# An extra strided product into the four-bank auxiliary PSUM tile, issued once from the input projection of the recurrence

A Trainium2 kernel in Tile, reviewed for correctness before it was run.

## The reference

~~~python
import numpy as np
import jax
import jax.numpy as jnp
def _softmax(x, axis=-1):
    return jax.nn.softmax(x, axis=axis)
def _gelu(x):
    return jax.nn.gelu(x, approximate=True)
def _silu(x):
    return jax.nn.silu(x)
def _sigmoid(x):
    return jax.nn.sigmoid(x)
def _layernorm(x, axis=-1, eps=1e-05):
    m = jnp.mean(x, axis=axis, keepdims=True)
    v = jnp.var(x, axis=axis, keepdims=True)
    return (x - m) / jnp.sqrt(v + eps)
def _scatter_add(tgt, idx, src, axis=0):
    return tgt.at[idx].add(src)
def _segment_sum(src, seg, n):
    return jax.ops.segment_sum(src, seg, n)
kernel_name = 'mk_cond_resid_d4_seqx_r4_c06ce8'
def setup_inputs(seed: int=0):
    np.random.seed(seed)
    _w = jnp.asarray
    def _rec_inputs():
        import jax
        import jax.numpy as jnp
        _rk = jax.random.key(seed)
        x = 4.136e-05 + 0.9999 * jax.random.normal(jax.random.fold_in(_rk, 1), (32, 256, 256), jnp.float32)
        _lenS = 256 - jax.random.randint(jax.random.fold_in(_rk, 7), (32,), 0, max(1, 256 // 4) + 1, jnp.int32)
        _lenS2 = 256 - jax.random.randint(jax.random.fold_in(_rk, 8), (32,), 0, max(1, 256 // 4) + 1, jnp.int32)
        cond_1024 = -0.00608245 + 1.00131 * jax.random.normal(jax.random.fold_in(_rk, 11), (32, 256), jnp.float32)
        return (x, cond_1024)
    x, cond_1024 = _rec_inputs()
    def _L0_cond_setup():
        import jax, jax.numpy as jnp
        import numpy as np
        B, T, D_IN, V_IN, E = (64, 128, 256, 256, 256)
        key = jax.random.key(seed)
        ks = jax.random.split(key, 16)
        s = 0.01
        return {'video': jax.random.normal(ks[0], (B, V_IN), jnp.float32), 'seq': jax.random.normal(ks[1], (B, T, D_IN), jnp.float32), 'W_z': jax.random.normal(ks[2], (D_IN, E), jnp.float32) * s, 'U_z': jax.random.normal(ks[3], (E, E), jnp.float32) * s, 'C_z': jax.random.normal(ks[4], (V_IN, E), jnp.float32) * s, 'b_z': jnp.zeros((E,), jnp.float32), 'W_r': jax.random.normal(ks[5], (D_IN, E), jnp.float32) * s, 'U_r': jax.random.normal(ks[6], (E, E), jnp.float32) * s, 'C_r': jax.random.normal(ks[7], (V_IN, E), jnp.float32) * s, 'b_r': jnp.zeros((E,), jnp.float32), 'W': jax.random.normal(ks[8], (D_IN, E), jnp.float32) * s, 'U': jax.random.normal(ks[9], (E, E), jnp.float32) * s, 'C': jax.random.normal(ks[10], (V_IN, E), jnp.float32) * s, 'b': jnp.zeros((E,), jnp.float32)}
    _L0_cond_all = _L0_cond_setup()
    _L0_cond_in = {k: v for k, v in _L0_cond_all.items() if k in ('W_z', 'U_z', 'C_z', 'b_z', 'W_r', 'U_r', 'C_r', 'b_r', 'W', 'U', 'C', 'b')}
    del _L0_cond_all
    def _L1_cond_setup():
        import jax, jax.numpy as jnp
        import numpy as np
        LATENT = 256
        key = jax.random.key(seed)
        k1, k2, k3, k4 = jax.random.split(key, 4)
        B, T, D = (64, 128, LATENT)
        h_t = jax.random.normal(k1, (B, D), dtype=jnp.float32)
        z = jax.random.normal(k2, (B, T, D), dtype=jnp.float32)
        bound = 1.0 / np.sqrt(2 * D)
        W = jax.random.uniform(k3, (D, 2 * D), minval=-bound, maxval=bound, dtype=jnp.float32)
        b = jax.random.uniform(k4, (D,), minval=-bound, maxval=bound, dtype=jnp.float32)
        alpha = jnp.full((D,), 0.1, dtype=jnp.float32)
        return {'h_t': h_t, 'z': z, 'W': W, 'b': b, 'alpha': alpha}
    _L1_cond_all = _L1_cond_setup()
    _L1_cond_in = {k: v for k, v in _L1_cond_all.items() if k in ('W', 'b', 'alpha')}
    del _L1_cond_all
    def _L2_cond_setup():
        import jax, jax.numpy as jnp
        import numpy as np
        EPS = 1e-08
        key = jax.random.key(seed)
        ks = jax.random.split(key, 8)
        B, S, D, H = (8, 512, 256, 256)
        scale = 1.0 / np.sqrt(D)
        return {'input_seq': jax.random.normal(ks[0], (B, S, D), dtype=jnp.float32), 'initial_hidden': jax.random.normal(ks[1], (B, H), dtype=jnp.float32), 'W_f': jax.random.normal(ks[2], (H, D), dtype=jnp.float32) * scale, 'b_f': jnp.zeros((H,), dtype=jnp.float32), 'W_i': jax.random.normal(ks[3], (H, D), dtype=jnp.float32) * scale, 'b_i': jnp.zeros((H,), dtype=jnp.float32), 'W_h': jax.random.normal(ks[4], (H, D), dtype=jnp.float32) * scale, 'b_h': jnp.zeros((H,), dtype=jnp.float32)}
    _L2_cond_all = _L2_cond_setup()
    _L2_cond_in = {k: v for k, v in _L2_cond_all.items() if k in ('W_f', 'b_f', 'W_i', 'b_i', 'W_h', 'b_h')}
    del _L2_cond_all
    def _L3_cond_setup():
        import jax, jax.numpy as jnp
        import numpy as np
        RANK = 8
        LN_EPS = 1e-05
        key = jax.random.key(seed)
        ks = jax.random.split(key, 8)
        B, T, D = (16, 256, 256)
        A = 256
        I = 256
        OUT = D * RANK * 4
        s = 0.02
        return {'x': jax.random.normal(ks[0], (B, T, D), jnp.float32), 'ada_emb': jax.random.normal(ks[1], (B, A), jnp.float32), 'base_up': jax.random.normal(ks[2], (D, D), jnp.float32) * s, 'base_down': jax.random.normal(ks[3], (D, D), jnp.float32) * s, 'ln_gamma': jnp.ones((A,), jnp.float32), 'ln_beta': jnp.zeros((A,), jnp.float32), 'W1': jax.random.normal(ks[4], (A, I), jnp.float32) / np.sqrt(A), 'bias1': jnp.zeros((I,), jnp.float32), 'W2': jax.random.normal(ks[5], (I, OUT), jnp.float32) / np.sqrt(I), 'bias2': jnp.zeros((OUT,), jnp.float32)}
    _L3_cond_all = _L3_cond_setup()
    _L3_cond_in = {k: v for k, v in _L3_cond_all.items() if k in ('base_up', 'base_down', 'ln_gamma', 'ln_beta', 'W1', 'bias1', 'W2', 'bias2')}
    del _L3_cond_all
    return {'x': x, 'cond_1024': cond_1024, 'L0_cond_W_z': _L0_cond_in['W_z'], 'L0_cond_U_z': _L0_cond_in['U_z'], 'L0_cond_C_z': _L0_cond_in['C_z'], 'L0_cond_b_z': _L0_cond_in['b_z'], 'L0_cond_W_r': _L0_cond_in['W_r'], 'L0_cond_U_r': _L0_cond_in['U_r'], 'L0_cond_C_r': _L0_cond_in['C_r'], 'L0_cond_b_r': _L0_cond_in['b_r'], 'L0_cond_W': _L0_cond_in['W'], 'L0_cond_U': _L0_cond_in['U'], 'L0_cond_C': _L0_cond_in['C'], 'L0_cond_b': _L0_cond_in['b'], 'L1_cond_W': _L1_cond_in['W'], 'L1_cond_b': _L1_cond_in['b'], 'L1_cond_alpha': _L1_cond_in['alpha'], 'L2_cond_W_f': _L2_cond_in['W_f'], 'L2_cond_b_f': _L2_cond_in['b_f'], 'L2_cond_W_i': _L2_cond_in['W_i'], 'L2_cond_b_i': _L2_cond_in['b_i'], 'L2_cond_W_h': _L2_cond_in['W_h'], 'L2_cond_b_h': _L2_cond_in['b_h'], 'L3_cond_base_up': _L3_cond_in['base_up'], 'L3_cond_base_down': _L3_cond_in['base_down'], 'L3_cond_ln_gamma': _L3_cond_in['ln_gamma'], 'L3_cond_ln_beta': _L3_cond_in['ln_beta'], 'L3_cond_W1': _L3_cond_in['W1'], 'L3_cond_bias1': _L3_cond_in['bias1'], 'L3_cond_W2': _L3_cond_in['W2'], 'L3_cond_bias2': _L3_cond_in['bias2']}
def reference(x, cond_1024, L0_cond_W_z, L0_cond_U_z, L0_cond_C_z, L0_cond_b_z, L0_cond_W_r, L0_cond_U_r, L0_cond_C_r, L0_cond_b_r, L0_cond_W, L0_cond_U, L0_cond_C, L0_cond_b, L1_cond_W, L1_cond_b, L1_cond_alpha, L2_cond_W_f, L2_cond_b_f, L2_cond_W_i, L2_cond_b_i, L2_cond_W_h, L2_cond_b_h, L3_cond_base_up, L3_cond_base_down, L3_cond_ln_gamma, L3_cond_ln_beta, L3_cond_W1, L3_cond_bias1, L3_cond_W2, L3_cond_bias2):
    import jax
    import jax.numpy as jnp
    def _L0_cond_ref(video, seq, W_z, U_z, C_z, b_z, W_r, U_r, C_r, b_r, W, U, C, b):
        import jax, jax.numpy as jnp
        import numpy as np
        B, T, D_IN, V_IN, E = (64, 128, 256, 256, 256)
        vz = video @ C_z + b_z
        vr = video @ C_r + b_r
        vh = video @ C + b
        xz = jnp.einsum('btd,de->bte', seq, W_z)
        xr = jnp.einsum('btd,de->bte', seq, W_r)
        xh = jnp.einsum('btd,de->bte', seq, W)
        def step(h, xs):
            xzt, xrt, xht = xs
            z = jax.nn.sigmoid(xzt + h @ U_z + vz)
            r = jax.nn.sigmoid(xrt + h @ U_r + vr)
            hh = jnp.tanh(xht + r * h @ U + vh)
            h_new = (1.0 - z) * h + z * hh
            return (h_new, h_new)
        h0 = jnp.zeros((seq.shape[0], U.shape[0]), seq.dtype)
        xs = (jnp.swapaxes(xz, 0, 1), jnp.swapaxes(xr, 0, 1), jnp.swapaxes(xh, 0, 1))
        _, out_t = jax.lax.scan(step, h0, xs)
        return jnp.swapaxes(out_t, 0, 1)
    def _L1_cond_ref(h_t, z, W, b, alpha):
        import jax, jax.numpy as jnp
        import numpy as np
        LATENT = 256
        D = h_t.shape[-1]
        Wh = W[:, :D]
        Wz = W[:, D:]
        leak = 1.0 - alpha
        def step(h, z_t):
            gate = jax.nn.sigmoid(h @ Wh.T + z_t @ Wz.T + b)
            h_new = jnp.tanh(h * leak + gate * z_t)
            return (h_new, h_new)
        _, hs = jax.lax.scan(step, h_t, jnp.swapaxes(z, 0, 1))
        return jnp.swapaxes(hs, 0, 1)
    def _L2_cond_ref(input_seq, initial_hidden, W_f, b_f, W_i, b_i, W_h, b_h):
        import jax, jax.numpy as jnp
        import numpy as np
        EPS = 1e-08
        forget_gate = jax.nn.sigmoid(jnp.einsum('bsd,hd->bsh', input_seq, W_f) + b_f)
        input_gate = jax.nn.sigmoid(jnp.einsum('bsd,hd->bsh', input_seq, W_i) + b_i)
        gate_sum = forget_gate + input_gate + EPS
        forget_norm = forget_gate / gate_sum
        input_norm = input_gate / gate_sum
        candidate = jnp.einsum('bsd,hd->bsh', input_seq, W_h) + b_h
        new_info = input_norm * candidate
        log_ret = jnp.log(forget_norm + EPS)
        log_cumprod = jnp.cumsum(log_ret, axis=1)
        B, _, H = log_cumprod.shape
        padded = jnp.concatenate([jnp.zeros((B, 1, H), dtype=log_cumprod.dtype), log_cumprod], axis=1)
        scaling = jnp.exp(log_cumprod[:, -1:, :] - padded[:, :-1, :])
        hidden = jnp.cumsum(scaling * new_info, axis=1)
        hidden = hidden + jnp.exp(log_cumprod) * initial_hidden[:, None, :]
        return hidden
    def _L3_cond_ref(x, ada_emb, base_up, base_down, ln_gamma, ln_beta, W1, bias1, W2, bias2):
        import jax, jax.numpy as jnp
        import numpy as np
        RANK = 8
        LN_EPS = 1e-05
        B, T, D = x.shape
        R = RANK
        mu = jnp.mean(ada_emb, axis=-1, keepdims=True)
        var = jnp.mean(jnp.square(ada_emb - mu), axis=-1, keepdims=True)
        c = (ada_emb - mu) / jnp.sqrt(var + LN_EPS) * ln_gamma + ln_beta
        h = jax.nn.gelu(c @ W1 + bias1, approximate=False)
        w = h @ W2 + bias2
        a1, b1, a2, b2 = [t.reshape(B, D, R) for t in jnp.split(w, 4, axis=-1)]
        u = jnp.einsum('btd,bdr->btr', x, a2)
        mid = jnp.einsum('btd,dl->btl', x, base_down) + jnp.einsum('btr,blr->btl', u, b2)
        mid = jax.nn.gelu(mid, approximate=False)
        v = jnp.einsum('blr,btl->btr', b1, mid)
        out = jnp.einsum('btl,kl->btk', mid, base_up) + jnp.einsum('bkr,btr->btk', a1, v)
        return x + out
    x = x + _L0_cond_ref(cond_1024, x, L0_cond_W_z, L0_cond_U_z, L0_cond_C_z, L0_cond_b_z, L0_cond_W_r, L0_cond_U_r, L0_cond_C_r, L0_cond_b_r, L0_cond_W, L0_cond_U, L0_cond_C, L0_cond_b)
    x = x + _L1_cond_ref(cond_1024, x, L1_cond_W, L1_cond_b, L1_cond_alpha)
    x = x + _L2_cond_ref(x, cond_1024, L2_cond_W_f, L2_cond_b_f, L2_cond_W_i, L2_cond_b_i, L2_cond_W_h, L2_cond_b_h)
    x = x + _L3_cond_ref(x, cond_1024, L3_cond_base_up, L3_cond_base_down, L3_cond_ln_gamma, L3_cond_ln_beta, L3_cond_W1, L3_cond_bias1, L3_cond_W2, L3_cond_bias2)
    return x
_drawn_inputs = setup_inputs
def setup_inputs(seed=0):
    import zlib
    import numpy as np
    out = dict(_drawn_inputs(seed))
    spreads = {'L0_cond_b_z': (0.0, 2.0),
     'L0_cond_b_r': (0.0, 2.0),
     'L0_cond_b': (0.0, 0.1),
     'L1_cond_alpha': (0.10000000149011612, 0.6),
     'L2_cond_b_f': (0.0, 2.0),
     'L2_cond_b_i': (0.0, 2.0),
     'L2_cond_b_h': (0.0, 2.0),
     'L3_cond_ln_gamma': (1.0, 0.2),
     'L3_cond_ln_beta': (0.0, 0.1),
     'L3_cond_bias1': (0.0, 0.1),
     'L3_cond_bias2': (0.0, 0.1)}
    factors = {'L0_cond_W_z': 6.018,
     'L0_cond_U_z': 44.35,
     'L0_cond_C_z': 8.0,
     'L0_cond_W_r': 64.0,
     'L0_cond_U_r': 64.0,
     'L0_cond_C_r': 56.228,
     'L1_cond_b': 8.0,
     'L2_cond_W_f': 4.16,
     'L2_cond_W_i': 4.186,
     'L3_cond_base_up': 3.98,
     'L3_cond_base_down': 3.858,
     'L2_cond_W_h': 2.77}
    for name, (base, spread) in spreads.items():
        noise = np.random.default_rng([zlib.crc32(name.encode()), seed]).standard_normal(out[name].shape)
        drawn = base * np.exp(spread * noise) if base else spread * noise
        out[name] = jnp.asarray(drawn.astype(out[name].dtype))
    for name, factor in factors.items():
        out[name] = (out[name] * factor).astype(out[name].dtype)
    return out
~~~

## The kernel before

This version passed the check below.

~~~python
from contextlib import ExitStack
import concourse.bass as bass
import concourse.tile as tile
from concourse import mybir
from concourse.masks import make_identity
from concourse._compat import with_exitstack
FP = mybir.dt.float32
BF = mybir.dt.bfloat16
AF = mybir.ActivationFunctionType
ALU = mybir.AluOpType
AX = mybir.AxisListType
PSUM = bass.MemoryType.PSUM
P = 128
B = 32
T = 256
D = 256
NC = D // P
TB = 8
Q = 4
SQ = P // Q
S = D // Q
NB = T // TB
R = 8
GB = 4
NG = B // GB
CT = 32
CB = 8
NH = T // CT
NW_H = 6
EPS = 1e-8
VECS = ["l1_alpha", "b_f", "b_i", "b_c", "gamma", "beta", "bias1"]
@with_exitstack
def kernel_body(ctx: ExitStack, tc: tile.TileContext, a, out: bass.AP):
    nc = tc.nc
    const = ctx.enter_context(tc.tile_pool(name="const", bufs=1))
    big = ctx.enter_context(tc.tile_pool(name="big", bufs=1))
    def load_w(pool, name):
        w = pool.tile([P, NC, D], FP, name=f"w_{name}", tag=f"w_{name}")
        nc.sync.dma_start(out=w, in_=a[name].rearrange("(k p) e -> p k e", p=P))
        return w
    ident = const.tile([P, P], FP, name="ident")
    make_identity(nc, ident)
    anew = const.tile([P, NC, T], FP, name="anew")
    eps_ln = const.tile([P, 1], FP, name="eps_ln")
    eps_log = const.tile([P, 1], FP, name="eps_log")
    eps_sq = const.tile([P, 1], FP, name="eps_sq")
    condT = const.tile([P, NC, B], FP, name="condT")
    vecs = const.tile([P, len(VECS), NC], FP, name="vecs")
    def flat(x):
        return x.rearrange("p c b -> p (c b)")
    def vec(name, c):
        i = VECS.index(name)
        return vecs[:, i, c : c + 1]
    X2 = big.tile([P, NC, B, T], FP, name="X2")
    hyT = const.tile([P, NC, B], FP, name="hyT")
    dram = ctx.enter_context(tc.tile_pool(name="dram", bufs=1, space=bass.MemoryType.DRAM))
    w_ada = dram.tile([B, R * 4 * D], FP, name="w_ada")
    adapted = [dram.tile([GB, P, 2, NC * D], FP, name=f"adapted_{g}") for g in range(NG)]
    waiting = [dram.tile([P, 3, NC, NW_H, CB * CT], FP, name=f"gates_{q}") for q in range(B // CB)]
    w_f, w_i, w_n = (
        big.tile([P, NC, D], FP, name=f"w_{name}", tag=f"w_{name}")
        for name in ("W_f", "W_i", "W_c")
    )
    gu = ctx.enter_context(tc.tile_pool(name="gate_units", bufs=2))
    def load_gate_weights(w, name):
        nc.sync.dma_start(out=w, in_=a[name].rearrange("(k p) e -> p k e", p=P))
    def gate_product(ps, w, e, k, rows, h0, h1):
        nc.tensor.matmul(
            ps[:, 0 : (h1 - h0) * (rows.stop - rows.start) * CT].rearrange(
                "p (h b t) -> p h b t", h=h1 - h0, t=CT
            ),
            w[:, k, e * P : (e + 1) * P],
            X2[:, k, rows, h0 * CT : h1 * CT].rearrange("p b (h t) -> p h b t", t=CT),
            start=(k == 0),
            stop=(k == NC - 1),
        )
    def gate_unit(h, q, e, banks):
        t = {}
        def multiply(name, w, k):
            gate_product(banks[name], w, e, k, slice(q * CB, (q + 1) * CB), h, h + 1)
        def unit_tile(name):
            t[name] = gu.tile([P, CB * CT], FP, name=f"gate_{name}", tag=f"gate_{name}")
            return t[name]
        def sigmoid(name):
            nc.scalar.activation(
                unit_tile(name), banks[name], AF.Sigmoid, bias=vec("b_" + name, e)
            )
        def add_up():
            nc.vector.tensor_add(unit_tile("s"), t["f"], t["i"])
        def guard():
            nc.vector.scalar_tensor_tensor(
                unit_tile("g"), t["s"], EPS, t["f"], ALU.mult, ALU.add
            )
        def store(name):
            nc.sync.dma_start(out=waiting[q][:, "gsi".index(name), e, h], in_=t[name])
        return multiply, sigmoid, add_up, guard, store
    gi = ctx.enter_context(tc.tile_pool(name="gates_in", bufs=1))
    gated = {}
    def fetch_chunk(g, i, e):
        name = "gsi"[i]
        if e == 0:
            pool, bufs = (gp, 2) if i == 2 and g % 3 else (gi, 1)
            gated[name, g] = pool.tile(
                [P, NC, NH, GB * CT], FP, name=f"in_{name}", tag=f"in_{name}", bufs=bufs
            )
        q, half = divmod(g, CB // GB)
        cols = slice(half * GB * CT, (half + 1) * GB * CT)
        nc.sync.dma_start(out=gated[name, g][:, e, 0:NW_H], in_=waiting[q][:, i, e, :, cols])
    def fetch(g, i):
        for e in range(NC):
            fetch_chunk(g, i, e)
    am = ctx.enter_context(tc.tile_pool(name="matrices", bufs=4))
    matrices = {}
    def load_matrices(row, ms=slice(0, 2)):
        if ms.start == 0:
            matrices[row] = am.tile([P, 2 * NC * D], FP, name="wt", tag="wt").rearrange(
                "p (m c d) -> p m c d", m=2, d=D
            )
        nc.sync.dma_start(
            out=matrices[row][:, ms].rearrange("p m c d -> p m (c d)"),
            in_=adapted[row // GB][row % GB, :, ms],
        )
    with ExitStack() as rec:
        rw = rec.enter_context(tc.tile_pool(name="rec_w", bufs=1))
        xp = rec.enter_context(tc.tile_pool(name="rec_x", bufs=3))
        sp = rec.enter_context(tc.tile_pool(name="rec_s", bufs=6))
        ax = rec.enter_context(tc.tile_pool(name="aux", bufs=2))
        pa = rec.enter_context(tc.tile_pool(name="rec_pa", bufs=2, space=PSUM))
        ahead = ExitStack()
        ph_pool = ahead.enter_context(tc.tile_pool(name="ahead_ps", bufs=1, space=PSUM))
        U0, U1 = 2, 8
        U1_0 = 2
        CH = 256
        NW = R * 4 * D // (Q * CH)
        def four_banks(name):
            return px.tile([P, Q, 512], FP, name=name, tag="px")
        def chunk_tile(name):
            return [
                am.tile([P, Q * CH], FP, name=name, tag="wt").rearrange("p (j n) -> p j n", j=Q)
                for k in range(NC)
            ]
        def weights(name, g):
            w = rw.tile([P, NC, Q, g * S], FP, name=f"w_{name}", tag=f"w_{name}")
            return w, a[name].rearrange("(k p) j n -> p k j n", p=P)
        def load_wq(name, g):
            w, src = weights(name, g)
            nc.sync.dma_start(out=w, in_=src)
            return w
        xTs = {}
        def load_x(i):
            xTs[i] = xp.tile([P, NC, TB, B], FP, name=f"xT_{i}", tag="xT")
            nc.sync.dma_start(out=xTs[i], in_=a["xT"][:, i])
        transfers, products, moves, additions, sigmoids, sums = ({} for _ in range(6))
        def at(when, t, f, *args):
            when.setdefault(t, []).append((f, args))
        v, v2 = (rw.tile([P, Q, CH], FP, name=name) for name in ("v", "v2"))
        part, parts = (rw.tile([P, Q, CH], BF, name=name) for name in ("part", "parts"))
        def cast(dst, src, half):
            hs = slice(2 * half, 2 * half + 2)
            nc.vector.tensor_copy(dst[:, hs], src[:, hs])
        def rest(i, half):
            hs = slice(2 * half, 2 * half + 2)
            nc.vector.scalar_tensor_tensor(
                v2[:, hs], part[:, hs], masks[i], (v2 if i else v)[:, hs], ALU.mult, ALU.add
            )
        with tc.manual_schedule():
            nc.scalar.preload_act_table_set("sqrt_and_others")
            row = rw.tile([P, Q, CH], FP, name="row")
            nc.vector.memset(row, 0.0)
            first = rw.tile([P, B], FP, name="first")
            nc.gpsimd.memset(first, 0.0)
            nc.gpsimd.memset(first[0:1], 1.0)
            nc.gpsimd.memset(eps_ln, 1e-5)
            def load_row(src):
                nc.sync.dma_start(
                    out=row[0:1].rearrange("p j n -> p (j n)"), in_=src.partition_broadcast(1)
                )
            cond = rw.tile([B, D], FP, name="cond")
            nc.sync.dma_start(out=cond, in_=a["cond"])
            nc.sync.dma_start(out=condT, in_=a["condT"].rearrange("(k p) b -> p k b", p=P))
            nc.sync.dma_start(out=vecs, in_=a["vecs"])
            load_row(a["bias_rows"])
            w_c = [w[:, :, 0 : 3 * S] for w in chunk_tile("w_c")]
            for k in range(NC):
                nc.sync.dma_start(
                    out=w_c[k], in_=a["C_rzh"][k * P : (k + 1) * P]
                )
            w_1 = load_w(rw, "W1")
            load_x(0)
            w_x = load_wq("W_rzh", 3)
            w_urz = load_wq("U_rz", 2)
            w_uh = load_wq("U_h", 1)
            w_1z = load_wq("l1_Wz", 1)
            w_1h = load_wq("l1_Wh", 1)
            load_x(1)
            down = load_w(rw, "base_down")
            up = load_w(rw, "base_upT")
            masks = []
            for s in range(1, 3):
                mask = rw.tile([P, 1], FP, name=f"mask_{s}")
                nc.gpsimd.memset(mask, -1.0)
                nc.gpsimd.memset(mask[0 : s * B], 0.0)
                masks.append(mask)
            eye3f = rw.tile([P, B], FP, name="eye3f")
            for s in range(1, 3):
                nc.gpsimd.tensor_add(
                    eye3f,
                    ident[:, 0:B] if s == 1 else eye3f,
                    ident[:, s * B : (s + 1) * B],
                )
            eye3 = rw.tile([P, B], BF, name="eye3")
            nc.gpsimd.tensor_copy(eye3, eye3f)
            mu = rw.tile([B, 1], FP, name="mu")
            nc.vector.tensor_reduce(mu, cond, AX.X, ALU.add)
            nc.vector.tensor_scalar(mu, mu, 1.0 / D, None, ALU.mult)
            xc = rw.tile([B, D], FP, name="xc")
            nc.vector.tensor_scalar(xc, cond, mu, None, ALU.subtract)
            sq = rw.tile([B, D], FP, name="sq")
            nc.vector.tensor_mul(sq, xc, xc)
            var = rw.tile([B, 1], FP, name="var")
            nc.vector.tensor_reduce(var, sq, AX.X, ALU.add)
            sd = rw.tile([B, 1], FP, name="sd")
            nc.scalar.activation(sd, var, AF.Sqrt, bias=eps_ln[:B], scale=1.0 / D)
            nc.scalar.preload_act_table_set("gelu_and_others")
            rs = rw.tile([B, 1], FP, name="rs")
            nc.vector.reciprocal(rs, sd)
            nc.vector.tensor_scalar(xc, xc, rs, None, ALU.mult)
            leak = rw.tile([P, NC], FP, name="leak")
            i = VECS.index("l1_alpha")
            nc.gpsimd.tensor_scalar(leak, vecs[:, i], -1.0, 1.0, ALU.mult, ALU.add)
            def rows_into(ps, j0):
                for s in range(Q):
                    nc.tensor.matmul(
                        ps[s * B : (s + 1) * B],
                        first,
                        row[:, j0 : j0 + 2].rearrange("p j n -> p (j n)"),
                        start=True,
                        stop=False,
                        skip_group_check=True,
                        tile_position=(0, s * B),
                    )
            halves = [ph_pool.tile([P, 512], FP, name=f"pv_{half}") for half in range(2)]
            for half in range(2):
                rows_into(halves[half], 2 * half)
            pt, ph = (ph_pool.tile([P, NC, B], FP, name=name) for name in ("pt", "ph"))
            for k in range(NC):
                if k == 1:
                    for e in range(NC):
                        nc.tensor.transpose(pt[:, e], xc[:, e * P : (e + 1) * P], ident[:B, :B])
                for half, pv in enumerate(halves):
                    hs = slice(2 * half, 2 * half + 2)
                    for s in range(Q):
                        nc.tensor.matmul(
                            pv[s * B : (s + 1) * B].rearrange("p (j n) -> p j n", j=2)[
                                :, :, 0 : 3 * S
                            ],
                            condT[:, k, :],
                            w_c[k][:, hs, :],
                            start=False,
                            stop=False,
                            skip_group_check=True,
                            tile_position=(0, s * B),
                        )
            cT = rw.tile([P, NC, B], FP, name="cT")
            for k in range(NC):
                nc.vector.tensor_scalar(
                    cT[:, k], pt[:, k], vec("gamma", k), vec("beta", k), ALU.mult, ALU.add
                )
            for half, pv in enumerate(halves):
                hs = slice(2 * half, 2 * half + 2)
                nc.vector.tensor_copy(v[:, hs].rearrange("p j n -> p (j n)"), pv)
            cast(part, v, 0)
            cast(part, v, 1)
            rest(0, 0)
            for e in range(NC):
                for k in range(NC):
                    nc.tensor.matmul(
                        ph[:, e],
                        w_1[:, k, e * P : (e + 1) * P],
                        cT[:, k, :],
                        start=(k == 0),
                        stop=(k == NC - 1),
                    )
            for e in range(NC):
                nc.scalar.activation(hyT[:, e, :], ph[:, e], AF.Gelu, bias=vec("bias1", e))
            nc.scalar.preload_act_table_set("sigmoid_and_others")
            ahead.close()
        px = rec.enter_context(tc.tile_pool(name="aux_ps", bufs=1, space=PSUM))
        pg = px.tile([P, 2, CB * CT], FP, name="pg", tag="pg")
        for t, (f, *args) in (
            (1, (rest, 0, 1)),
            (2, (cast, part, v2, 0)),
            (3, (cast, part, v2, 1)),
            (4, (rest, 1, 0)),
            (5, (rest, 1, 1)),
            (6, (cast, parts, v2, 0)),
            (6, (cast, parts, v2, 1)),
        ):
            at(additions, t, f, *args)
        def piece(first, add, *args):
            t = max(first, piece.next)
            at(additions, t, add, *args)
            piece.next = t + 1
            return t
        piece.next = 0
        def ada_weights(n, t):
            c0 = n * Q * CH
            tiles = {}
            def load(k, half):
                if k == half == 0:
                    tiles["w2"] = chunk_tile("w2")
                hs = slice(2 * half, 2 * half + 2)
                at_col = c0 + 2 * half * CH
                nc.sync.dma_start(
                    out=tiles["w2"][k][:, hs],
                    in_=a["W2"][:, k, at_col : at_col + 2 * CH].rearrange(
                        "p (j n) -> p j n", j=2
                    ),
                )
            def load_bias():
                b2 = tiles["b2"] = ax.tile([P, CH], FP, name="b2", tag="b2")
                for j in range(Q):
                    nc.sync.dma_start(
                        out=b2[j * B : (j + 1) * B],
                        in_=a["bias2"][c0 + j * CH : c0 + (j + 1) * CH].partition_broadcast(B),
                    )
            def multiply(k):
                if k == 0:
                    tiles["pw"] = four_banks("pw")[:, 0, 0:CH]
                for j in range(Q):
                    done = nc.tensor.matmul(
                        tiles["pw"][j * B : (j + 1) * B],
                        hyT[:, k, :],
                        tiles["w2"][k][:, j, :],
                        start=(k == 0),
                        stop=(k == NC - 1),
                        skip_group_check=True,
                        tile_position=(0, j * B),
                    )
                return done
            def move():
                wn = tiles["wn"] = ax.tile([P, CH], FP, name="wn", tag="wn")
                nc.scalar.copy(wn, tiles["pw"])
            def add(half):
                wn, hs = tiles["wn"], bass.ts(half, CH // 2)
                return nc.gpsimd.tensor_add(wn[:, hs], wn[:, hs], tiles["b2"][:, hs])
            def store():
                for j in range(Q):
                    nc.sync.dma_start(
                        out=w_ada[:, c0 + j * CH : c0 + (j + 1) * CH],
                        in_=tiles["wn"][j * B : (j + 1) * B],
                    )
            for k in range(NC):
                for half in range(2):
                    at(transfers, t - 5 + 2 * k + half, load, k, half)
            at(transfers, t - 2, load_bias)
            for k in range(NC):
                at(products, t + k, multiply, k)
            at(moves, t + 2, move)
            for half in range(2):
                at(additions, t + 2 + half, add, half)
            at(transfers, t + 4, store)
        A1, B1, A2, B2 = range(4)
        CUTS = [slice(c * D // 5, (c + 1) * D // 5) for c in range(5)]
        wbs = {}
        def ada_rows(g):
            wb = wbs[g] = ax.tile([P, 4, D], FP, name="wb", tag="wb")
            for j in range(GB):
                nc.sync.dma_start(
                    out=wb[j * SQ : j * SQ + R],
                    in_=w_ada[g * GB + j].rearrange("(r s d) -> r s d", s=4, d=D),
                )
        def ada_matrix(g, m, c, t):
            left, right, base = ((A2, B2, down), (B1, A1, up))[m]
            pw = four_banks("pw")[:, :, 0:D]
            ws = {}
            def multiply():
                for j in range(GB):
                    rows = slice(j * SQ, j * SQ + R)
                    nc.tensor.matmul(
                        pw[:, j],
                        wbs[g][rows, left, c * P : (c + 1) * P],
                        wbs[g][rows, right, :],
                        start=True,
                        stop=True,
                        tile_position=(j * SQ, 0),
                    )
            def add(cut):
                if cut.start == 0:
                    ws[g] = ax.tile([P, GB, D], FP, name="wm", tag="wm")
                nc.vector.tensor_add(
                    ws[g][:, :, cut],
                    pw[:, :, cut],
                    base[:, c, cut].unsqueeze(1).to_broadcast([P, GB, cut.stop - cut.start]),
                )
            def store(j):
                nc.sync.dma_start(
                    out=adapted[g][j, :, m, c * D : (c + 1) * D], in_=ws[g][:, j]
                )
            at(products, t, multiply)
            for cut in CUTS:
                done = piece(t + 1, add, cut)
            for j in range(GB):
                at(transfers, done + 1 + j // 2, store, j)
            return done
        t = 5
        for n in range(NW):
            ada_weights(n, t)
            t += 4
        t += 4
        for g in range(NG):
            at(transfers, t - 3 if g == 0 else t - 8, ada_rows, g)
            for m in range(2):
                for c in range(NC):
                    t = 1 + ada_matrix(g, m, c, t)
        for i, (w, name) in enumerate(((w_f, "W_f"), (w_i, "W_i"), (w_n, "W_c"))):
            at(transfers, 26 + 2 * i, load_gate_weights, w, name)
        free = [t for t in range(CT + 3, T) if t not in products]
        free = sorted(free + list(range(T - 24, T - 4, 2)))
        stored = {}
        for h in range(NW_H):
            for q in range(B // CB):
                for e in range(NC):
                    while free[0] < (h + 1) * CT + 3:
                        free.pop(0)
                    multiply, sigmoid, add_up, guard, store = gate_unit(
                        h, q, e, {"f": pg[:, 0], "i": pg[:, 1]}
                    )
                    for name, w in (("f", w_f), ("i", w_i)):
                        for k in range(NC):
                            t = free.pop(0)
                            at(products, t, multiply, name, w, k)
                        at(sigmoids, t, sigmoid, name)
                    at(sums, t + 1, add_up)
                    at(sums, t + 2, guard)
                    for n, name in enumerate("isg"):
                        stored[q] = t + 2 + n // 2 + (n == 2)
                        at(transfers, stored[q], store, name)
        for n, (row, m) in enumerate((row, m) for row in range(GB) for m in range(2)):
            at(transfers, T - 48 + 2 * n, load_matrices, row, slice(m, m + 1))
        for n, (i, e) in enumerate((i, e) for i in (2, 0, 1) for e in range(NC)):
            at(transfers, min(stored[0] + 2 + 2 * n, T), fetch_chunk, 0, i, e)
        assert max(*transfers, *products, *moves, *additions, *sums) <= T
        def due(when, t):
            return [f(*args) for f, args in when.get(t, ())]
        def product(ps, cols, hT, w):
            for k in range(NC):
                for j in range(Q):
                    last = nc.tensor.matmul(
                        ps[j * B : (j + 1) * B, cols],
                        hT[:, k, :],
                        w[:, k, j, :],
                        start=False,
                        stop=False,
                        skip_group_check=True,
                        tile_position=(0, j * B),
                    )
            return last
        def after(later, earlier):
            tc.add_manual_dep(
                later.ins,
                earlier.ins.name,
                mybir.DependencyInfo(mybir.DependencyClass.Sync, mybir.DependencyReason.DATA),
                reason="a wait taken early",
            )
        def begin(tag, cols, steps, t):
            n = cols.stop - cols.start
            left, right = (ident[:, 0:B], v) if t < 8 else (eye3, parts)
            ps = pa.tile([P, 512], FP, name=f"p_{tag}", tag=f"p_{tag}", bufs=2 if tag == "0" else 1)
            for j in range(Q):
                nc.tensor.matmul(
                    ps[j * B : (j + 1) * B, 0 : steps * n].rearrange("p (u n) -> p u n", n=n),
                    left,
                    right[:, j, cols].unsqueeze(1).to_broadcast([P, steps, n]),
                    start=True,
                    stop=False,
                    skip_group_check=True,
                    tile_position=(0, j * B),
                )
            return ps
        def cols_0(t, first, last):
            at = t // 2 % U0 * 3 * S
            return slice(at + first * S, at + (last + 1) * S)
        def cols_1(s):
            u = s if s < U1_0 else (s - U1_0) % U1
            return slice(u * S, (u + 1) * S)
        def step_tile(name):
            return sp.tile([P, NC, B], FP, name=name, tag=name)
        others = [rw.tile([P, S, 2], FP, name=f"other_{i}") for i in range(4)]
        for other in others:
            nc.gpsimd.memset(other, 0.0)
        def pair_tile(name, bufs=3):
            return sp.tile([P, S, 2], FP, name=name, tag=name, bufs=bufs)
        def multiply_add(name, other, pairs, parts=1):
            done = pair_tile(name)
            for part in range(parts):
                ns = bass.ts(part, S // parts)
                nc.vector.tensor_tensor_scan(
                    *(x[:, ns].rearrange("p n u -> p (n u)") for x in (done, other, pairs)), 0.0,
                    ALU.mult, ALU.add,
                )
            return done[:, :, 1]
        def turned(name, src):
            dst = step_tile(name)
            for c in range(NC):
                nc.vector.transpose(dst[:, c], src[:, bass.ts(c, B)])
            return dst
        def by_chunk(x):
            return x.rearrange("p (c b) -> p c b", b=B)
        def by_halves(dst, src, function):
            for c in range(NC):
                nc.scalar.activation(dst[:, bass.ts(c, B)], src[:, bass.ts(c, B)], function)
        def x_of(t):
            return xTs[t // TB][:, :, t % TB, :]
        p_0, p_1, pairs1, h1s = {}, {}, {}, {}
        def project(t):
            if t // 2 % U0 == 0:
                ps = begin("0", slice(0, 3 * S), U0, t)
                for u in range(U0):
                    p_0[t + 2 * u] = ps
            return product(p_0[t], cols_0(t, 0, 2), x_of(t), w_x)
        def begin_1(s, steps):
            ps = begin("1", slice(3 * S, 4 * S), steps, s)
            for u in range(steps):
                p_1[s + u] = ps
        with tc.manual_schedule():
            h1T = condT
            project(0)
            late = None
            def finish_1():
                nonlocal h1T
                s, pre = late
                h1T = h1s[s] = step_tile("h1T")
                nc.scalar.activation(flat(h1T), pre, AF.Tanh)
            def residual(s):
                return nc.gpsimd.tensor_add(
                    X2[:, :, :, s], by_chunk(pairs1.pop(s)[:, :, 0]), h1s.pop(s)
                )
            for t in range(T + 1):
                s, run0, run1 = t - 1, t < T, t >= 1
                due(transfers, t)
                if run0 and t % TB == 0 and t // TB + 2 < NB:
                    load_x(t // TB + 2)
                if run0:
                    keep = pair_tile("keep")
                    z, kept = keep[:, :, 0], keep[:, :, 1]
                    if t > 0:
                        rz_done = product(p_0[t], cols_0(t, 0, 1), hT, w_urz)
                        r = sp.tile([P, S], FP, name="r", tag="r")
                        by_halves(r, p_0[t][:, cols_0(t, 0, 0)], AF.Sigmoid)
                    else:
                        nc.gpsimd.memset(kept, 0.0)
                    z_done = nc.scalar.activation(z, p_0[t][:, cols_0(t, 1, 1)], AF.Sigmoid)
                if late is not None:
                    finish_1()
                    late = None
                due(moves, t)
                due(products, t)
                if run1:
                    if s == 0:
                        begin_1(0, U1_0)
                    done = product(p_1[s], cols_1(s), by_chunk(pairs1[s][:, :, 0]), w_1z)
                    if run0:
                        after(done, z_done)
                rh_done = kept_done = None
                if run0 and t > 0:
                    rh = sp.tile([P, S], FP, name="rh", tag="rh")
                    for c in range(NC):
                        cs = bass.ts(c, B)
                        rh_done = nc.vector.tensor_mul(rh[:, cs], r[:, cs], h[:, cs])
                    rhT = turned("rhT", rh)
                    product(p_0[t], cols_0(t, 2, 2), rhT, w_uh)
                    kept_done = nc.vector.scalar_tensor_tensor(
                        kept, z, 1.0, h, ALU.subtract, ALU.mult, reverse0=True
                    )
                    after(kept_done, rz_done)
                if t >= 3:
                    done = residual(t - 3)
                    if rh_done is not None:
                        after(done, rh_done)
                for done in due(additions, t):
                    if done is not None:
                        after(done, kept_done)
                due(sums, t)
                if run1:
                    product(p_1[s], cols_1(s), h1T, w_1h)
                if run0:
                    other = others[t % 2]
                    by_halves(other[:, :, 1], p_0[t][:, cols_0(t, 2, 2)], AF.Tanh)
                    h = multiply_add("h", other, keep, NC)
                    hT = turned("hT", h)
                    pairs1[t] = pair_tile("pairs1", 6)
                    nc.gpsimd.tensor_add(by_chunk(pairs1[t][:, :, 0]), x_of(t), hT)
                    if t + 1 < T:
                        project(t + 1)
                if run1:
                    gt = sp.tile([P, S], FP, name="gt", tag="gt")
                    nc.scalar.activation(gt, p_1[s][:, cols_1(s)], AF.Sigmoid)
                    for c in range(NC):
                        nc.scalar.activation(
                            by_chunk(pairs1[s][:, :, 1])[:, c], h1T[:, c], AF.Copy,
                            scale=leak[:, c : c + 1],
                        )
                    if t % U1 == U1_0 and run0:
                        begin_1(t, min(U1, T - t))
                    due(sigmoids, t)
                    other = others[2 + t % 2]
                    nc.vector.transpose(other[:, :, 1], gt)
                    late = s, multiply_add("pre", other, pairs1[s])
            finish_1()
            for s in (T - 2, T - 1):
                residual(s)
    nc.gpsimd.memset(anew, 1.0)
    nc.gpsimd.memset(anew[:, :, 0:1], 0.0)
    nc.gpsimd.memset(eps_log, EPS)
    nc.gpsimd.memset(eps_sq, EPS * EPS)
    gp = ctx.enter_context(tc.tile_pool(name="cum_g", bufs=2))
    ap = ctx.enter_context(tc.tile_pool(name="ad", bufs=4))
    pp = ctx.enter_context(tc.tile_pool(name="cum_ps", bufs=2, space=PSUM))
    def group_tile(name, bufs=None, cols=T):
        return gp.tile([P, GB, NC, cols], FP, name=name, tag=name, bufs=bufs)
    fs, ss, ccs, ws, pcs, parts_f = {}, {}, {}, {}, {}, {}
    mids, ys = {}, {}
    LATE = slice(NW_H, NH)
    def late_gates(g, e):
        ps = pp.tile([P, 2, 256], FP, name="ps_g", tag="ps_g")
        for gate, w in enumerate((w_f, w_i)):
            for k in range(NC):
                gate_product(ps[:, gate], w, e, k, slice(g * GB, (g + 1) * GB), NW_H, NH)
        dst = parts_f[g, e] = gu.tile([P, 256], FP, name="gate_f", tag="gate_f")
        nc.scalar.activation(dst, ps[:, 0], AF.Sigmoid, bias=vec("b_f", e))
        nc.scalar.activation(late(g, "i", e), ps[:, 1], AF.Sigmoid, bias=vec("b_i", e))
    def late(g, name, e):
        return gated[name, g][:, e, LATE].rearrange("p h n -> p (h n)")
    def late_sum(g, e):
        return nc.vector.tensor_add(late(g, "s", e), parts_f[g, e], late(g, "i", e))
    def late_guard(g, e):
        return nc.vector.scalar_tensor_tensor(
            late(g, "g", e), late(g, "s", e), EPS, parts_f.pop((g, e)), ALU.mult, ALU.add
        )
    def candidate(g, u):
        r, e = divmod(u, NC)
        b0 = g * GB + r * 2
        ps = pp.tile([P, 512], FP, name="ps_c", tag="ps_c")
        pcs[g, u] = ps.rearrange("p (h n) -> p h n", h=NH)
        for k in range(NC):
            gate_product(ps, w_n, e, k, slice(b0, b0 + 2), 0, NH)
    def weigh(g, u):
        r, e = divmod(u, NC)
        m = gated["i", g][:, e, :, r * 2 * CT : (r + 1) * 2 * CT]
        return nc.vector.scalar_tensor_tensor(
            m, pcs.pop((g, u)), vec("b_c", e), m, ALU.add, ALU.mult
        )
    def logs(g, q):
        if g not in fs:
            fs[g], ss[g] = group_tile("f", 1), group_tile("s", 1)
        for name, dst, eps in (("g", fs[g], eps_sq), ("s", ss[g], eps_log)):
            nc.scalar.activation(
                dst[:, 2 * q : 2 * q + 2].rearrange("p b e (h t) -> p (e h) b t", t=CT),
                gated[name, g].rearrange("p e h (b t) -> p (e h) b t", t=CT)[
                    :, :, 2 * q : 2 * q + 2
                ],
                AF.Ln,
                bias=eps,
            )
    def sum_logs(g, b, e):
        if g not in ccs:
            ccs[g], ws[g] = group_tile("cc", cols=T + 1), group_tile("w")
            nc.gpsimd.memset(ccs[g][:, :, :, 0:1], 0.0)
        return nc.vector.tensor_tensor_scan(
            ccs[g][:, b, e, 1 : T + 1], fs[g][:, b, e], ss[g][:, b, e], 0.0,
            ALU.add, ALU.subtract,
        )
    def exponents(g, b):
        return nc.vector.tensor_add(ws[g][:, b], ccs[g][:, b, :, 0:T], ss[g][:, b])
    def exps(g, b):
        for e in range(NC):
            w, cc = ws[g][:, b, e], ccs[g][:, b, e]
            nc.scalar.activation(w, w, AF.Exp, bias=cc[:, T : T + 1], scale=-1.0)
        cc = ccs[g][:, b, :, 1 : T + 1]
        nc.scalar.activation(cc, cc, AF.Exp)
    def scale_new(g, b):
        w = ws[g][:, b].rearrange("p e (h t) -> p (e h) t", t=CT)
        m = gated["i", g].rearrange("p e h n -> p (e h) n")[:, :, b * CT : (b + 1) * CT]
        return nc.vector.tensor_mul(w, m, w)
    def sum_new(g, b):
        w = flat(ws[g][:, b])
        return nc.vector.tensor_tensor_scan(w, flat(anew), w, 0.0, ALU.mult, ALU.add)
    def add_first(g, b, e):
        row, w = g * GB + b, ws[g][:, b, e]
        return nc.vector.scalar_tensor_tensor(
            w, ccs[g][:, b, e, 1 : T + 1], condT[:, e, row : row + 1], w, ALU.mult, ALU.add
        )
    def add_hidden(g, b):
        x = X2[:, :, g * GB + b, :]
        after(nc.gpsimd.tensor_add(x, x, ws[g][:, b]), on_vector)
    def times(row, m, src):
        ps = pp.tile([P, NC, T], FP, name="ps_l3", tag="ps_l3", bufs=4)
        for e in range(NC):
            for k in range(NC):
                nc.tensor.matmul(
                    ps[:, e, :],
                    matrices[row][:, m, k, e * P : (e + 1) * P],
                    src[:, k, :],
                    start=(k == 0),
                    stop=(k == NC - 1),
                )
        return ps
    def middle(g, b):
        row = g * GB + b
        ps = times(row, 0, X2[:, :, row, :])
        mids[row] = ap.tile([P, NC, T], FP, name="mid", tag="mid", bufs=5)
        nc.scalar.activation(mids[row], ps, AF.Gelu)
    def last(g, b):
        row = g * GB + b
        ys[row] = times(row, 1, mids.pop(row))
    def finish(g, b):
        row = g * GB + b
        y = ap.tile([P, NC, T], FP, name="y", tag="y")
        done = nc.vector.tensor_add(y, ys.pop(row), X2[:, :, row, :])
        nc.sync.dma_start(out=out[:, row], in_=y)
        if row + GB < B:
            load_matrices(row + GB)
        return done
    STAGES = {
        "lf": (late_gates, 0), "ls": (late_sum, 0), "lg": (late_guard, 0),
        "c": (candidate, 0), "m": (weigh, 0), "ln": (logs, 0), "in": (fetch, -1),
        "sum": (sum_logs, 1), "w": (exponents, 1), "exp": (exps, 1),
        "new": (scale_new, 2), "cum": (sum_new, 2), "h0": (add_first, 2), "x": (add_hidden, 2),
        "mid": (middle, 2), "last": (last, 2), "y": (finish, 2),
    }
    TURN = """
        lf:0 new:2 new:3 cum:2 sum:0.0 mid:1 in:2 mid:0 sum:1.0 cum:3 h0:2.0 lf:1 sum:0.1
        sum:3.1 last:1 sum:1.1 sum:3.0 w:1 exp:1 h0:3.1 h0:2.1 w:0 ls:0 h0:3.0 ls:1 c:0
        sum:2.0 w:3 lg:0 lg:1 x:2 m:0 y:1 x:3 exp:0 last:0 c:1 m:1 exp:3 c:3 y:0 mid:2 mid:3
        new:1 sum:2.1 new:0 w:2 cum:0 cum:1 c:2 h0:0.1 h0:0.0 exp:2 ln:1 h0:1.1 h0:1.0 ln:0
        last:2 x:1 m:3 last:3 y:2 in:1 x:0 m:2 in:0 y:3
    """
    with tc.manual_schedule():
        tables, on_vector = False, None
        for turn in range(NG + 2):
            for word in TURN.split():
                name, place = word.split(":")
                f, ago = STAGES[name]
                args = [int(n) for n in place.split(".")]
                if name in ("new", "cum", "h0", "x") and args[0] < 2:
                    ago -= 1
                g = turn - ago
                if not 0 <= g < NG:
                    continue
                if name in ("exp", "ln"):
                    if not tables:
                        nc.scalar.preload_act_table_set("natural_log_exp_and_others")
                    tables = True
                elif name in ("lf", "mid"):
                    tables = False
                on_vector = f(g, *args) or on_vector
def _laid_out(v):
    import numpy as np
    v = {k: np.asarray(x) for k, x in v.items()}
    packed = [
        v["L1_cond_alpha"], v["L2_cond_b_f"], v["L2_cond_b_i"], v["L2_cond_b_h"],
        v["L3_cond_ln_gamma"], v["L3_cond_ln_beta"], v["L3_cond_bias1"],
    ]
    w1 = v["L1_cond_W"].T
    w2 = v["L3_cond_W2"].reshape(NC, P, 4, D, R).transpose(1, 0, 4, 2, 3)
    def quarters(*ws):
        cut = [w.reshape(*w.shape[:-1], NC, Q, SQ) for w in ws]
        x = np.stack(cut, axis=-4)
        x = np.moveaxis(x, -2, -4)
        return x.reshape(*x.shape[:-4], Q, len(ws) * S)
    named = {
        "xT": v["x"].reshape(B, NB, TB, NC, P).transpose(4, 1, 3, 2, 0),
        "cond": v["cond_1024"],
        "condT": v["cond_1024"].T,
        "vecs": np.stack(packed).reshape(len(VECS), NC, P).transpose(2, 0, 1),
        "C_rzh": quarters(v["L0_cond_C_r"], v["L0_cond_C_z"], v["L0_cond_C"]),
        "W_rzh": quarters(v["L0_cond_W_r"], v["L0_cond_W_z"], v["L0_cond_W"]),
        "U_rz": quarters(v["L0_cond_U_r"], v["L0_cond_U_z"]),
        "U_h": quarters(v["L0_cond_U"]),
        "l1_Wz": quarters(w1[D:]), "l1_Wh": quarters(w1[:D]),
        "bias_rows": quarters(
            v["L0_cond_b_r"], v["L0_cond_b_z"], v["L0_cond_b"], v["L1_cond_b"]
        ).reshape(-1),
        "W_f": v["L2_cond_W_f"].T, "W_i": v["L2_cond_W_i"].T, "W_c": v["L2_cond_W_h"].T,
        "base_down": v["L3_cond_base_down"], "base_upT": v["L3_cond_base_up"].T,
        "W1": v["L3_cond_W1"],
        "W2": w2.reshape(P, NC, R * 4 * D),
        "bias2": v["L3_cond_bias2"].reshape(4, D, R).transpose(2, 0, 1).reshape(-1),
    }
    return {k: np.ascontiguousarray(x) for k, x in named.items()}
def kernel(**inputs):
    import numpy as np
    import concourse.bacc as bacc
    from concourse.bass_utils import run_bass_kernel_spmd
    nc = bacc.Bacc("TRN2", target_bir_lowering=False, num_devices=1)
    arrays, args = {}, {}
    for name, x in _laid_out(inputs).items():
        arrays[f"in_{name}_dram"] = x
        args[name] = nc.dram_tensor(
            f"in_{name}_dram", x.shape, mybir.dt.from_np(x.dtype), kind="ExternalInput"
        ).ap()
    out = nc.dram_tensor("out_0_dram", (P, B, NC, T), FP, kind="ExternalOutput").ap()
    with tile.TileContext(nc) as tc:
        kernel_body(tc, args, out)
    r = run_bass_kernel_spmd(nc, [arrays], core_ids=[0])
    y = np.asarray(r.results[0]["out_0_dram"]).reshape(P, B, NC, T)
    return np.ascontiguousarray(y.transpose(1, 3, 2, 0)).reshape(B, T, D)
~~~

## The change

When the projection for step 6 is issued, one additional TensorE product is formed from the first half of that step's input and the first quarter of `w_x`. It goes to a fresh tile of the four-bank `px` tag, as three blocks of 64 columns spaced 256 apart. The result stands apart from the recurrence's own accumulators `p_0` and `p_1`, so the step's arithmetic and the outputs stay as they were.

~~~diff
--- before.py
+++ after.py
@@ -517,8 +517,13 @@
             if t // 2 % U0 == 0:
                 ps = begin("0", slice(0, 3 * S), U0, t)
                 for u in range(U0):
                     p_0[t + 2 * u] = ps
+            if t == 6:
+                both = px.tile([P, Q, 512], FP, name="t6", tag="px")
+                nc.tensor.matmul(
+                    both[0:32].rearrange("p (a) n -> p (a n)")[:, 448 : 448 + 3 * 256].rearrange("p (u n) -> p u n", n=256)[:, :, 0:64],
+                    x_of(t)[:, 0], w_x[:, 0, 0, :].rearrange("p (u n) -> p u n", n=64), start=True, stop=True, skip_group_check=True, tile_position=(0, 0))
             return product(p_0[t], cols_0(t, 0, 2), x_of(t), w_x)
         def begin_1(s, steps):
             ps = begin("1", slice(3 * S, 4 * S), steps, s)
             for u in range(steps):
~~~

## The check

The check is the build for the chip, then a run in the instruction-level simulator with its race detector on. The run must end, and the outputs must be finite and agree with the reference within bounds. The ways it can end:

A. it passes
B. a data race: two accesses to the same memory (SBUF, PSUM or DRAM) that nothing orders, a PSUM bank conflict among them
C. a semaphore race: a wait that different increments can meet, or an increment or clear that is not ordered with a wait and can change what the wait sees
D. deadlock or hang: instructions wait on each other for ever, whether the build finds the cycle, the simulator stops, or the run times out
E. NaN or inf turns up in an output or on the way
F. wrong values: finite, but they differ from the reference by more than the check allows
G. a read of memory that was never written or still holds another tile's data, or an access out of bounds
H. the build refuses the kernel: no space, an operand or instruction that the hardware rules do not allow, or a check of the builder such as low-precision accumulation
I. the chip stops the program with an error

## The review, before the run

The change adds one tile and one matmul, inside `project`, under `if t == 6`. Everything else passed before, so the risk lies in that instruction's operands and in the slot it takes.

**Operands.** `x_of(6)[:, 0]` is `xTs[0][:, 0, 6, :]`, 128 x 32, loaded by `load_x(0)` and still the live x tile. `w_x[:, 0, 0, :]` has 3*S = 192 columns and splits into 3 x 64. The output slice is 32 x 3 x 64. Shapes agree, all operands are fp32, `tile_position=(0, 0)` fits an output that starts at partition 0, and both inputs are written. Safe.

**Where the output lies.** `both[0:32]` is flattened to 2048 fp32 columns. The slice `448 : 448 + 3 * 256` is columns 448 to 1215, inside the tile. With n=256 and `[:, :, 0:64]`, the blocks are 448-511, 704-767 and 960-1023. A bank holds 512 fp32 columns. The first block ends exactly at the end of bank 0, and the other two lie in bank 1.

No single run crosses a boundary and the count is only 192, yet the instruction writes two banks. The Trainium skill's "PSUM — Partial Sum Buffer" page says that one matmul instruction can target only one bank on this chip. It also says that a start flag clears written-bits only in the bank of the start address. A count check (192 <= 512) would let this through; a check on the first and last address refuses it.

All older products stay in one bank. `begin` fills at most 8*64 = 512 columns, `ada_matrix` writes `pw[:, j]` with 256 columns in bank j, and `times` writes `ps[:, e, :]` in half a bank.

**The slot.** The PSUM budget is full: `p_0` 2 banks, `p_1` 1, `pg` 1, `px` 4. `aux_ps` has bufs=1, so tag `px` has a single slot.

`ada_weights(0, 5)` puts `multiply(0)` at step 5, `multiply(1)` at step 6 and `move` at step 7. `project(6)` is called at the end of step 5 by `project(t + 1)`. The order on TensorE is therefore `multiply(0)` into `pw`, the new matmul into `both`, then `multiply(1)` into `pw`.

`both` needs the slot that `pw` gives up only after `nc.scalar.copy(wn, tiles["pw"])`. That copy waits for `multiply(1)`, which stands behind the new matmul in a `manual_schedule` block. This is a cycle over one slot. If the instruction itself were accepted, the build would stop here with a deadlock.

**Which comes first.** A refusal of the operand by the matmul builder happens at the call, while the kernel is traced. The slot cycle is only found when the schedule is made, on leaving the tile context. A refusal left to the compiler back end would come after the cycle. The forecast therefore turns on whether the builder compares the banks of the whole access pattern.

**Other suspicions.**
- Values: nobody reads `both`, and `p_0[6]` is still opened by `begin` at t=4 and accumulated by the unchanged `product`. Wrong sums would need the new start flag to clear bank 0 under `pw`, which requires two live tiles in one slot; Tile does not allow that.
- Race or bank conflict: the tile is tracked like any other, and no other engine touches it. Closed.
- Semaphores: no hand-written increments or waits are added. Closed.
- Uninitialised reads: the only new reads are of x and `w_x`, both loaded. Closed.
- Python: `px` is bound before `project(0)` runs, and `"p (a) n -> p (a n)"` is an unusual but plain regrouping of 4 x 512.

The place that deserves the least trust is the output pattern of the new matmul, with the single `px` slot close behind.

Chances: A 2%, B 2%, C 0%, D 38%, E 1%, F 2%, G 2%, H 52%, I 1%.

Forecast: H.

## The result

The version deadlocked.

~~~text
DeadlockException: Deadlock detected!
Tile xT_3_894 (needed by I-895, InstDMACopy from kernel.py::152) is waiting for a slot of tag 'xT' of pool 'rec_x' (bufs=3); all of that tag's slots are held by xT_0_143, xT_1_155, xT_2_298.
Tile t6_709 (needed by I-710, InstMatmult from kernel.py::523) is waiting for a slot of tag 'px' of pool 'aux_ps' (bufs=1); all of that tag's slots are held by pw_661.
If the tiles on a line above must be live at the same time, raise bufs= for their tag or give some of them another tag.
  line 809, in kernel: with tile.TileContext(nc) as tc:
~~~

## Why

The fault is a second claim on a single slot, made between two halves of an earlier product. The lines are `if t == 6:` and `both = px.tile([P, Q, 512], FP, name="t6", tag="px")`, with the matmul that first writes `both`. The pool is opened with `bufs=1`, so tag `px` has one slot. `four_banks` hands out tiles of that same tag.

**Code order, counted out.** `ada_weights(0, 5)` registers `multiply(0)` in `products` for step 5, `multiply(1)` for step 6, and `move` in `moves` for step 7. In the loop, `due(products, t)` comes before `project(t + 1)`, so `project(6)` runs at the end of step 5. The sequence is:

1. Step 5: `multiply(0)` first writes `pw`, which takes the slot. It is the first `px`-tagged tile of the loop, so this is `pw_661`.
2. End of step 5: the added matmul, `I-710`, first writes `t6_709`.
3. Step 6: `multiply(1)` adds the second half of the contraction (`k` = 1) into the same columns of `pw`.
4. Step 7: `nc.scalar.copy(wn, tiles["pw"])` is the last reader of `pw`.

The holder therefore stands before the waiter, but two accessors of the holder stand after it. `I-710` waits until `pw_661` gives up its slot. That needs the copy, and the copy needs `multiply(1)`. `multiply(1)` is behind `I-710` on TensorE, inside `with tc.manual_schedule():`. Moving `multiply(1)` alone ahead of `I-710` would not be enough if ScalarE's order is fixed too: the copy of step 7 stands behind the step-6 activations that read `p_0[6]`, and these need the `product` of `project(6)`, which is also behind `I-710`. The report fits a fixed order, though no text shown defines `manual_schedule`.

**The xT line is a consequence.** `load_x(3)` is called at step 8, since `t // TB + 2` is 3 there. It needs one of three slots. `xT_0` was written before the loop and is still to be read by `I-710` itself, by `project(7)` and by the `pairs1` addition of step 7. TensorE has stopped at the end of step 5, so `xT_0` is never released. The transfers run ahead and stop at that load. More `xT` buffers would not free `pw`.

**Repair.** None is shown. The smallest is to delete the added block: no line reads `both`, and what remains is the version that passed. Keeping the block and changing the test to `t == 8` would place it at the end of step 7, after `move` and before the next `multiply(0)` at step 9. By this count that removes the slot cycle (not run). It would leave the output pattern as it is.

The message's advice to raise `bufs` does not fit. `p_0` takes 2 banks, `p_1` 1, `pg` 1 and `px` 4, which is all 8. Another 4-bank slot has no room. Another tag for a tile of this size fails for the same reason.

**Not part of this failure.** The column arithmetic of the output, 448-511, 704-767 and 960-1023, spans banks 0 and 1. The instruction was still traced and numbered `I-710`, and the stop is about its slot, not its operand. The extra `start=True` also plays no part, because the two tiles never share the slot at one time.

**Not settled.** Whether a later build step or the simulator would object to one matmul writing two banks was not reached by this run.

## On a chip

The build stops, so no program reaches a chip. If the same order were emitted, TensorE would wait at the added matmul for a release that depends on its own later `multiply(1)`, which is the unsatisfiable wait that the Trainium skill's "Debugging Trainium Hangs" page lists among causes of a hang. This rests on that page and the code order; what silicon does with the two-bank output is not shown.

## The review in hindsight

The review named the cause and chose another letter. Its section on the slot has the right steps: `multiply(0)`, the new matmul, `multiply(1)`, then the copy, and "This is a cycle over one slot." The report names exactly that holder and that waiter.

The step that went wrong is the weighing. The review wrote that the forecast "turns on whether the builder compares the banks of the whole access pattern", and then gave the refusal the larger chance. Its remarks on what such a check would do, and when, are conditional and are not refuted. The skill page states that one matmul can target one bank; it does not say that the call tests this. No code shown contains the check either. That the older products each stay in one bank says nothing about whether a wider one is refused.

The two suspicions had different footing. The cycle followed from printed lines: `bufs=1`, the tag `px`, the steps 5, 6 and 7, and `project(t + 1)` after `due(products, t)`. The refusal hung on an unseen check, yet it got 52% against 38%. Weighing counted lines above a supposed check would have given D.

The report's `xT` line was not foreseen, but it only follows from the same stop.

## What to carry to other kernels

When a change adds a tile under an existing tag, list every access of the tag's other tiles in emitted order, deferred calls included, and see whether the new first write falls between a holder's first write and its last read. With one slot and a fixed order on the engine, a holder's remaining write placed behind the waiter closes a cycle. In a deadlock report, look for the line whose holder is waiting on the waiter's own engine; other lines can be consequences. A hardware rule on a page is not evidence that the builder tests it at the call.
